# A change to a kernel

A Trainium2 kernel in Tile for eight cores. Each change is traced through the code before it is run; then its result is given, and at the end why.

## The inputs

From the reference program:

~~~python
kernel_name = 'mk_recurrent_d1_jaxref_r8_7c90e2'
~~~

The reference program's inputs, by name, type and shape, before any split over the cores:

~~~text
L0_attn_x: bfloat16 [4, 1024, 256]
L0_attn_q_w: bfloat16 [256, 256]
L0_attn_q_b: bfloat16 [256]
L0_attn_k_w: bfloat16 [256, 256]
L0_attn_k_b: bfloat16 [256]
L0_attn_v_w: bfloat16 [256, 256]
L0_attn_v_b: bfloat16 [256]
L0_attn_o_w: bfloat16 [256, 256]
L0_attn_o_b: bfloat16 [256]
L0_ffn_gate_w: bfloat16 [256, 8]
L0_ffn_fc1_w: bfloat16 [8, 256, 256]
L0_ffn_fc1_b: bfloat16 [8, 256]
L0_ffn_fc2_w: bfloat16 [8, 256, 256]
L0_ffn_fc2_b: bfloat16 [8, 256]
L0_ffn_alpha: bfloat16 [8]
~~~

## The kernel

This version passes the check below.

~~~python
from contextlib import ExitStack
import concourse.bass as bass
from concourse import mybir
F32 = mybir.dt.float32
BF16 = mybir.dt.bfloat16
U32 = mybir.dt.uint32
ACTF = mybir.ActivationFunctionType
ALU = mybir.AluOpType
ENG = mybir.EngineType
SHIFT = 38.0
EPS = 1e-5
def input_shard_spec():
    return {"L0_attn_x": (("core_a", "core_b"), None, None)}
def kernel(tc, ins, outs):
    nc = tc.nc
    out = outs[0]
    x = ins["L0_attn_x"]
    with ExitStack() as st:
        st.enter_context(nc.allow_low_precision(reason="bf16 operands, fp32 accumulation"))
        st.enter_context(nc.allow_non_contiguous_dma(reason="small bias loads"))
        sb = st.enter_context(tc.sbuf_pool(name="sb", bufs=1))
        wk = st.enter_context(tc.sbuf_pool(name="wk", bufs=2))
        pb = st.enter_context(tc.sbuf_pool(name="pb", bufs=3))
        big = st.enter_context(tc.psum_pool(name="big", bufs=3))
        sm = st.enter_context(tc.psum_pool(name="sm", bufs=1))
        dram = st.enter_context(tc.tile_pool(name="dr", bufs=1, space=bass.MemoryType.DRAM))
        st.enter_context(tc.manual_schedule(
            engines={ENG.PE, ENG.Activation, ENG.DVE, ENG.Pool}))
        xr = x[0].rearrange("(j p) d -> p j d", p=128)
        xa = sb.tile([128, 8, 256], BF16, name="xa")
        wnat = {n: sb.tile([128, 2, 256], BF16, name=f"w{n}n") for n in "qkvo"}
        qraw = sb.tile([1, 4, 4, 16], BF16, name="qraw")
        kraw = sb.tile([1, 4, 4, 16], BF16, name="kraw")
        vrow = sb.tile([1, 256], BF16, name="vrow")
        qrow = sb.tile([1, 4, 4, 32], BF16, name="qrow")
        krow = sb.tile([1, 4, 4, 32], BF16, name="krow")
        gwt = sb.tile([128, 2, 8], BF16, name="gwt")
        f1 = sb.tile([128, 8, 2, 256], BF16, name="f1")
        f2 = sb.tile([128, 8, 2, 256], BF16, name="f2")
        fb1 = sb.tile([128, 8, 2], BF16, name="fb1")
        alp = sb.tile([128, 8], BF16, name="alp")
        def load_x(eng, t):
            js = slice(2 * t, 2 * t + 2)
            eng.dma_start(out=xa[:, js, :], in_=xr[:, js, :])
        def load_w(eng, n):
            eng.dma_start(
                out=wnat[n][:],
                in_=ins[f"L0_attn_{n}_w"][:, :].rearrange("(c p) d -> p c d", p=128),
            )
        def load_f(eng, t_, n, e):
            eng.dma_start(
                out=t_[:, e : e + 4],
                in_=ins[f"L0_ffn_{n}_w"][e : e + 4].rearrange("e (c p) i -> p e c i", p=128),
            )
        load_x(nc.sync, 0)
        nc.scalar.dma_start(
            out=qraw[:], in_=ins["L0_attn_q_b"][:].rearrange("(o t g d) -> o t g d", o=1, t=4, g=4)
        )
        load_x(nc.sync, 1)
        nc.scalar.dma_start(
            out=kraw[:], in_=ins["L0_attn_k_b"][:].rearrange("(o t g d) -> o t g d", o=1, t=4, g=4)
        )
        load_w(nc.sync, "q")
        load_w(nc.scalar, "k")
        load_x(nc.sync, 2)
        load_x(nc.scalar, 3)
        load_w(nc.sync, "v")
        nc.scalar.dma_start(
            out=gwt[:], in_=ins["L0_ffn_gate_w"][:, :].rearrange("(c p) e -> p c e", p=128)
        )
        nc.scalar.dma_start(out=vrow[:], in_=ins["L0_attn_v_b"][:].partition_broadcast(1))
        every = sb.tile([128, 4, 8, 256], BF16, name="every")
        cc = st.enter_context(
            tc.collective(replica_groups=[list(range(8))], shared_outs=[every[:]], sems=3)
        )
        pid = nc.partition_id()
        h = pid % 2
        xo = sb.tile([128, 4, 256], BF16, name="xo")
        xor = x[0].rearrange("(t p h) d -> h p t d", t=4, p=128, h=2)
        nc.sync.dma_start(out=xo[:], in_=xor[bass.ds(h, 1)][0])
        load_f(nc.sync, f1, "fc1", 0)
        nc.sync.dma_start(
            out=fb1[:], in_=ins["L0_ffn_fc1_b"][:, :].rearrange("e (c p) -> p e c", p=128)
        )
        load_f(nc.sync, f1, "fc1", 4)
        nc.sync.dma_start(out=alp[:], in_=ins["L0_ffn_alpha"][:].partition_broadcast(128))
        load_w(nc.sync, "o")
        load_f(nc.sync, f2, "fc2", 0)
        load_f(nc.sync, f2, "fc2", 4)
        def iota(ap, pat, base=0, cm=0):
            nc.gpsimd.iota(ap, pat, base=base, channel_multiplier=cm,
                           allow_small_or_imprecise_dtypes=True)
        pidx = sb.tile([128, 1], F32, name="pidx")
        idc = sb.tile([128, 128], F32, name="idc")
        jlo = sb.tile([128, 128], F32, name="jlo")
        irow = sb.tile([1, 128], F32, name="irow")
        thr = sb.tile([128, 1], F32, name="thr")
        par = sb.tile([128, 8], F32, name="par")
        mhalf = sb.tile([128, 4], F32, name="mhalf")
        hsrc = sb.tile([128, 2], F32, name="hsrc")
        wqT = sb.tile([128, 2, 16, 32], BF16, name="wqT")
        wkT = sb.tile([128, 2, 16, 32], BF16, name="wkT")
        VA = sb.tile([128, 8, 16, 17], BF16, name="VA")
        ones = sb.tile([128, 128], BF16, name="ones")
        cmb = sb.tile([128, 4, 32], BF16, name="cmb")
        cT = sb.tile([128, 4, 128], BF16, name="cT")
        fb2 = sb.tile([128, 256], BF16, name="fb2")
        obr = sb.tile([128, 256], BF16, name="obr")
        PO = [sb.tile([128, 4, 4, 128], BF16, name=f"po{i}") for i in range(2)]
        one1 = sb.tile([1, 128], BF16, name="one1")
        e17r = sb.tile([1, 4, 32], BF16, name="e17r")
        e0r = sb.tile([1, 4, 32], BF16, name="e0r")
        ident = sb.tile([128, 128], BF16, name="ident")
        hv = sb.tile([128, 1], F32, name="hv")
        perm = sb.tile([128, 128], BF16, name="perm")
        jrow16 = sb.tile([1, 128], BF16, name="jrow16")
        irow16 = sb.tile([1, 128], BF16, name="irow16")
        mA = sb.tile([128, 2, 128], BF16, name="mA")
        mB = sb.tile([128, 2, 64], BF16, name="mB")
        iota(pidx[:], [[0, 1]], cm=1)
        iota(idc[:], [[1, 128]])
        iota(jlo[:, 0:64], [[2, 64]])
        iota(jlo[:, 64:128], [[2, 64]], base=1)
        nc.vector.memset(hsrc[:, 0:1], 0.0)
        nc.vector.memset(hsrc[:, 1:2], 1.0)
        nc.vector.memset(mhalf[:], -0.5)
        nc.vector.memset(qrow[:], 0.0)
        nc.vector.memset(krow[:], 0.0)
        nc.vector.memset(qrow[:, :, :, 0:1], 1.0)
        nc.vector.memset(krow[:, :, :, 17:18], 1.0)
        nc.vector.memset(wqT[:], 0.0)
        nc.vector.tensor_scalar(out=ident[:], in0=idc[:], scalar1=pidx[:], scalar2=None,
                                op0=ALU.is_equal)
        nc.gpsimd.memset(one1[:], 1.0)
        nc.gpsimd.memset(e17r[:], 0.0)
        nc.gpsimd.memset(e17r[:, :, 17:18], 1.0)
        nc.gpsimd.memset(e0r[:], 0.0)
        nc.gpsimd.memset(e0r[:, :, 0:1], -1.0)
        iota(irow[:], [[2, 128]])
        nc.gpsimd.memset(wkT[:], 0.0)
        def c_perm():
            nc.vector.tensor_copy(out=hv[:], in_=hsrc[:, bass.ds(h, 1)])
            nc.vector.tensor_scalar(out=jlo[:, 0:64], in0=jlo[:, 0:64], scalar1=hv[:],
                                    scalar2=None, op0=ALU.add)
            nc.vector.tensor_scalar(out=jlo[:, 64:128], in0=jlo[:, 64:128], scalar1=hv[:],
                                    scalar2=None, op0=ALU.subtract)
            nc.vector.tensor_scalar(out=perm[:], in0=jlo[:], scalar1=pidx[:], scalar2=None,
                                    op0=ALU.is_equal)
        def c_rows():
            nc.vector.tensor_copy(out=jrow16[:], in_=jlo[0:1, :])
            nc.vector.tensor_scalar(out=irow16[:], in0=irow[:], scalar1=hv[0:1, :], scalar2=None,
                                    op0=ALU.add)
            nc.vector.tensor_copy(out=qrow[:, :, :, 1:17], in_=qraw[:])
            nc.vector.tensor_scalar(out=krow[:, :, :, 1:17], in0=kraw[:], scalar1=0.25,
                                    scalar2=None, op0=ALU.mult)
        def mask_consts():
            for b in range(2):
                thb = sb.tile([128, 1], F32, name=f"thb{b}")
                nc.vector.tensor_scalar(out=thb[:], in0=thr[:], scalar1=2.0 * b, scalar2=hv[:],
                                        op0=ALU.add, op1=ALU.add)
                nc.vector.tensor_scalar(out=mB[:, b, :], in0=jlo[:, 0:64], scalar1=thb[:],
                                        scalar2=None, op0=ALU.is_equal)
                nc.vector.tensor_scalar(out=mA[:, b, :], in0=jlo[:], scalar1=thb[:],
                                        scalar2=-1.0e30, op0=ALU.is_gt, op1=ALU.mult)
        def pool1():
            for g in range(4):
                iota(thr[32 * g : 32 * g + 32, :], [[0, 1]], cm=4)
            nc.gpsimd.memset(VA[:, :, :, 0:1], 1.0)
        def pool2():
            nc.gpsimd.memset(PO[0][:, :, :, 0:64], 0.0)
            nc.gpsimd.memset(ones[:], 1.0)
            iota(par[:], [[1, 8]])
        def pool3():
            nc.gpsimd.memset(cmb[:], 0.0)
            nc.gpsimd.memset(cT[:], 0.0)
            nc.gpsimd.memset(fb2[:], 0.0)
            nc.gpsimd.dma_start(out=fb2[0:8, :], in_=ins["L0_ffn_fc2_b"][:, :])
            nc.gpsimd.memset(obr[:], 0.0)
            nc.gpsimd.dma_start(out=obr[0:1, :], in_=ins["L0_attn_o_b"][:].partition_broadcast(1))
            nc.gpsimd.memset(PO[1][:, :, :, 0:64], 0.0)
        CQ = sb.tile([128, 4, 128], F32, name="CQ")
        CK = sb.tile([128, 4, 128], F32, name="CK")
        def cq_ck():
            cp = big.tile([128, 2, 4, 128], F32, name="big", tag="big")
            for T in range(4):
                nc.tensor.matmul(out=cp[:, 0, T, :], lhsT=qrow[:, T].rearrange("o g d -> o (g d)"),
                                 rhs=one1[:], start=True, stop=False)
                nc.tensor.matmul(out=cp[:, 0, T, :], lhsT=e17r[:].rearrange("o g d -> o (g d)"),
                                 rhs=jrow16[:], start=False, stop=True)
                nc.tensor.matmul(out=cp[:, 1, T, :], lhsT=krow[:, T].rearrange("o g d -> o (g d)"),
                                 rhs=one1[:], start=True, stop=False)
                nc.tensor.matmul(out=cp[:, 1, T, :], lhsT=e0r[:].rearrange("o g d -> o (g d)"),
                                 rhs=irow16[:], start=False, stop=True)
            nc.scalar.activation(out=CQ[:], in_=cp[:, 0], func=ACTF.Copy)
            nc.scalar.activation(out=CK[:], in_=cp[:, 1], func=ACTF.Copy)
        wvT = sb.tile([128, 2, 256], BF16, name="wvT")
        woT = sb.tile([128, 2, 256], BF16, name="woT")
        def wtrans(n):
            tag = "mm" if n in "qv" else "oacc"
            ps = sm.tile([128, 2, 256], BF16, name=tag, tag=tag)
            for oc in range(2):
                for kc in range(2):
                    nc.tensor.transpose(
                        out=ps[:, kc, oc * 128 : (oc + 1) * 128],
                        in_=wnat[n][:, oc, kc * 128 : (kc + 1) * 128],
                        identity=ident[:],
                    )
            if n in "qk":
                nc.scalar.activation(
                    out=(wqT if n == "q" else wkT)[:, :, :, 1:17],
                    in_=ps[:].rearrange("p c (h d) -> p c h d", d=16),
                    func=ACTF.Copy, scale=1.0 if n == "q" else 0.25,
                )
            else:
                nc.scalar.activation(out=(wvT if n == "v" else woT)[:], in_=ps[:], func=ACTF.Copy)
        xn = sb.tile([128, 8, 256], BF16, name="xn")
        xnT = sb.tile([128, 2, 8, 128], BF16, name="xnT")
        QT = sb.tile([128, 4, 8, 128], BF16, name="QT")
        KT = sb.tile([128, 4, 4, 128], BF16, name="KT")
        lnb = {}
        def ln_stats(t):
            st6 = wk.tile([128, 2, 6], F32, name="st6")
            mv = wk.tile([128, 2, 2], F32, name="mv")
            rs = wk.tile([128, 2], F32, name="rs")
            for i in range(2):
                nc.vector.bn_stats(out=st6[:, i, :], in_=xa[:, 2 * t + i, :])
                nc.vector.bn_aggr(out=mv[:, i, :], in_=st6[:, i, :])
            nc.vector.tensor_scalar(out=rs[:], in0=mv[:, :, 1], scalar1=EPS, scalar2=None,
                                    op0=ALU.add)
            nc.gpsimd.tensor_tensor(out=rs[:], in0=rs[:], in1=mhalf[:, 0:2], op=ALU.pow)
            lnb[t] = (mv, rs)
        def ln_apply(t):
            mv, rs = lnb[t]
            for i in range(2):
                nc.vector.tensor_scalar(
                    out=xn[:, 2 * t + i, :], in0=xa[:, 2 * t + i, :], scalar1=mv[:, i, 0:1],
                    scalar2=rs[:, i : i + 1], op0=ALU.subtract, op1=ALU.mult,
                )
        def trans(t):
            ps = big.tile([128, 2, 2, 128], F32, name="big", tag="big")
            for kc in range(2):
                for i in range(2):
                    nc.tensor.matmul(
                        out=ps[:, kc, i, :], lhsT=xn[:, 2 * t + i, kc * 128 : (kc + 1) * 128],
                        rhs=perm[:], start=True, stop=True,
                    )
            nc.scalar.activation(out=xnT[:, :, 2 * t : 2 * t + 2, :], in_=ps[:], func=ACTF.Copy)
        qps = {}
        kvs = {}
        def q_mm(t):
            qp = qps[t] = big.tile([128, 4, 256], F32, name="big", tag="big")
            for T in range(4):
                for kc in range(2):
                    nc.tensor.matmul(
                        out=qp[:, T, :], lhsT=wqT[:, kc, 4 * T : 4 * T + 4, :],
                        rhs=xnT[:, kc, 2 * t : 2 * t + 2, :], start=kc == 0, stop=kc == 1,
                    )
        def q_ev(t):
            nc.vector.tensor_tensor(
                out=QT[:, :, 2 * t : 2 * t + 2, :],
                in0=qps[t][:].rearrange("p t (j c) -> p t j c", j=2),
                in1=CQ[:].unsqueeze(2).to_broadcast([128, 4, 2, 128]), op=ALU.add,
            )
        def kv_mm(t):
            kv = kvs[t] = big.tile([128, 2, 512], F32, name="big", tag="big")
            kp = kv[:, 0].rearrange("p (t c) -> p t c", t=4)
            for T in range(4):
                for kc in range(2):
                    nc.tensor.matmul(
                        out=kp[:, T, :], lhsT=wkT[:, kc, 4 * T : 4 * T + 4, :],
                        rhs=xnT[:, kc, 2 * t : 2 * t + 2, 0:64], start=kc == 0, stop=kc == 1,
                    )
            vp = kv[:, 1].rearrange("p (j c) -> p j c", j=2)
            for i in range(2):
                for kc in range(2):
                    nc.tensor.matmul(
                        out=vp[:, i, :], lhsT=xnT[:, kc, 2 * t + i, :], rhs=wvT[:, kc, :],
                        start=kc == 0, stop=False,
                    )
                nc.tensor.matmul(out=vp[:, i, :], lhsT=one1[:], rhs=vrow[:], start=False, stop=True)
        def k_ev(t):
            nc.vector.tensor_tensor(
                out=KT[:, :, t, :], in0=kvs[t][:, 0].rearrange("p (t c) -> p t c", t=4),
                in1=CK[:], op=ALU.add)
        def v_ev(t):
            nc.scalar.activation(
                out=VA[:, 2 * t : 2 * t + 2, :, 1:17],
                in_=kvs[t][:, 1].rearrange("p (j h d) -> p j h d", j=2, d=16), func=ACTF.Copy)
        xoT = sb.tile([128, 2, 512], BF16, name="xoT")
        G = sb.tile([128, 8, 512], BF16, name="G")
        fb1f = sb.tile([128, 8, 2], F32, name="fb1f")
        def router_pe():
            ps = big.tile([128, 2, 512], F32, name="big", tag="big")
            for kc in range(2):
                for J in range(8):
                    nc.tensor.matmul(
                        out=ps[:, kc, 64 * J : 64 * J + 64],
                        lhsT=xa[:, J, kc * 128 : (kc + 1) * 128], rhs=perm[:, 0:64],
                        start=True, stop=True)
            nc.scalar.activation(out=xoT[:], in_=ps[:], func=ACTF.Copy)
        def router_lg():
            lgp = sm.tile([128, 5, 8], F32, name="mm", tag="mm")
            for t in range(4):
                for kc in range(2):
                    nc.tensor.matmul(out=lgp[:, t, :], lhsT=xoT[:, kc, 128 * t : 128 * t + 128],
                                     rhs=gwt[:, kc, :], start=kc == 0, stop=kc == 1)
            for kc in range(2):
                nc.tensor.matmul(out=lgp[:, 4, :], lhsT=ones[:], rhs=gwt[:, kc, :],
                                 start=kc == 0, stop=kc == 1)
            return lgp
        def router_dve(lgp):
            nc.vector.tensor_copy(out=fb1f[:], in_=fb1[:])
            st2 = sb.tile([128, 4, 6], F32, name="st2")
            mv2 = sb.tile([128, 4, 2], F32, name="mv2")
            rs2 = sb.tile([128, 4], F32, name="rs2")
            for t in range(4):
                nc.vector.bn_stats(out=st2[:, t, :], in_=xo[:, t, :])
                nc.vector.bn_aggr(out=mv2[:, t, :], in_=st2[:, t, :])
            nc.vector.tensor_scalar(out=rs2[:], in0=mv2[:, :, 1], scalar1=EPS, scalar2=None,
                                    op0=ALU.add)
            nc.gpsimd.tensor_tensor(out=rs2[:], in0=rs2[:], in1=mhalf[:], op=ALU.pow)
            gs = sb.tile([128, 8], F32, name="gs")
            nc.vector.tensor_copy(out=gs[:], in_=lgp[:, 4, :])
            lg = sb.tile([128, 4, 8], F32, name="lg")
            nmg = sb.tile([128, 4, 8], F32, name="nmg")
            bc = [128, 4, 8]
            nc.vector.tensor_tensor(out=nmg[:], in0=gs[:].unsqueeze(1).to_broadcast(bc),
                                    in1=mv2[:, :, 0:1].to_broadcast(bc), op=ALU.mult)
            nc.vector.tensor_tensor(out=lg[:], in0=lgp[:, 0:4, :], in1=nmg[:], op=ALU.subtract)
            nc.vector.tensor_tensor(out=lg[:], in0=lg[:],
                                    in1=rs2[:].unsqueeze(2).to_broadcast(bc), op=ALU.mult)
            mx = sb.tile([128, 4, 8], F32, name="mx")
            mi = sb.tile([128, 4, 8], U32, name="mi")
            for t in range(4):
                nc.vector.max(out=mx[:, t, :], in_=lg[:, t, :])
                nc.vector.max_index(out=mi[:, t, :], in_max=mx[:, t, :], in_values=lg[:, t, :])
            mif = sb.tile([128, 4, 2], F32, name="mif")
            nc.vector.tensor_copy(out=mif[:], in_=mi[:, :, 0:2])
            dl = sb.tile([128, 4], F32, name="dl")
            ex = sb.tile([128, 4], F32, name="ex")
            w12 = sb.tile([128, 4, 2], F32, name="w12")
            nc.vector.tensor_tensor(out=dl[:], in0=mx[:, :, 1], in1=mx[:, :, 0], op=ALU.subtract)
            return lg, mif, dl, ex, w12, bc
        def router_exp(r):
            nc.scalar.activation(out=r[3][:], in_=r[2][:], func=ACTF.Exp)
        def router_dve2(r):
            lg, mif, dl, ex, w12, bc = r
            nc.vector.tensor_scalar(out=dl[:], in0=ex[:], scalar1=1.0, scalar2=None, op0=ALU.add)
            nc.vector.reciprocal(out=w12[:, :, 0], in_=dl[:])
            nc.vector.tensor_tensor(out=w12[:, :, 1], in0=ex[:], in1=w12[:, :, 0], op=ALU.mult)
            oh = sb.tile([128, 4, 2, 8], F32, name="oh")
            bc4 = [128, 4, 2, 8]
            nc.vector.tensor_tensor(
                out=oh[:], in0=par[:].unsqueeze(1).unsqueeze(1).to_broadcast(bc4),
                in1=mif[:].unsqueeze(3).to_broadcast(bc4), op=ALU.is_equal)
            nc.vector.tensor_tensor(out=oh[:], in0=oh[:],
                                    in1=w12[:].unsqueeze(3).to_broadcast(bc4), op=ALU.mult)
            nc.vector.tensor_tensor(out=lg[:], in0=oh[:, :, 0, :], in1=oh[:, :, 1, :], op=ALU.add)
            nc.vector.tensor_tensor(out=cmb[:, :, 0:8], in0=lg[:],
                                    in1=alp[:].unsqueeze(1).to_broadcast(bc), op=ALU.mult)
        def router_out():
            cps = sm.tile([32, 4, 128], BF16, name="mm", tag="mm")
            for t in range(4):
                nc.tensor.transpose(out=cps[:, t, :], in_=cmb[:, t, :], identity=ident[:])
            nc.vector.tensor_copy(out=cT[0:32], in_=cps[:])
            cd = dram.tile([8, 512], BF16, name="cd")
            nc.sync.dma_start(out=cd[:], in_=cT[0:8].rearrange("p t c -> p (t c)"))
            for e in range(0, 8, 4):
                nc.sync.dma_start(out=G[:, e : e + 4], in_=cd[e : e + 4, :].partition_broadcast(128))
        hT = sb.tile([128, 8, 2, 512], BF16, name="hT")
        def ffn1(e):
            hp = big.tile([128, 2, 512], F32, name="big", tag="big")
            for ic in range(2):
                for kc in range(2):
                    nc.tensor.matmul(
                        out=hp[:, ic, :], lhsT=f1[:, e, kc, ic * 128 : (ic + 1) * 128],
                        rhs=xnT[:, kc, :, 0:64], start=kc == 0, stop=kc == 1,
                    )
            for ic in range(2):
                nc.scalar.activation(out=hT[:, e, ic, :], in_=hp[:, ic, :], func=ACTF.Gelu,
                                     bias=fb1f[:, e, ic : ic + 1])
            nc.vector.tensor_tensor(
                out=hT[:, e], in0=hT[:, e], in1=G[:, e].unsqueeze(1).to_broadcast([128, 2, 512]),
                op=ALU.mult)
        gt = sb.tile([128, 4, 256], F32, name="gt")
        def ffn2(a):
            box = {}
            def first(i):
                if i == 0:
                    box["fp"] = sm.tile([128, 2, 256], F32, name="mm", tag="mm")
                nc.tensor.matmul(out=box["fp"][:, i, :], lhsT=cT[:, 2 * a + i, :], rhs=fb2[:],
                                 start=i == 0, stop=False, skip_group_check=True)
            def mid(i, e, ic):
                c = 128 * (2 * a + i)
                nc.tensor.matmul(
                    out=box["fp"][:, i, :], lhsT=hT[:, e, ic, c : c + 128], rhs=f2[:, e, ic, :],
                    start=False, stop=e == 7 and ic == 1, skip_group_check=True)
            def last():
                th = wk.tile([128, 2, 256], F32, name="th")
                nc.scalar.activation(out=th[:], in_=box["fp"][:], func=ACTF.Tanh, scale=0.5)
                nc.vector.scalar_tensor_tensor(out=gt[:, 2 * a : 2 * a + 2, :], in0=th[:],
                                               scalar=1.0, in1=box["fp"][:], op0=ALU.add,
                                               op1=ALU.mult)
            l = [lambda i=i: first(i) for i in range(2)]
            for e in range(8):
                for ic in range(2):
                    for i in range(2):
                        l.append(lambda i=i, e=e, ic=ic: mid(i, e, ic))
            l.append(last)
            return l
        oaccs = {}
        Ps = {}
        aTs = {}
        def qk_exp(t, J):
            imm = float(128 * J - 256 * t) - SHIFT
            odd = J == 2 * t + 1
            w = 64 if odd else 128
            lo = 128 - w
            P = PO[t % 2] if odd else pb.tile([128, 4, 4, 128], BF16, name="P")
            Ps[t, J] = P
            for gp in range(2):
                s = big.tile([128, 2, 512], F32, name="big", tag="big")
                for T in range(4):
                    for g2 in range(2):
                        g = 2 * gp + g2
                        nc.tensor.matmul(
                            out=s[:, g2, T * w : T * w + w],
                            lhsT=QT[32 * g : 32 * g + 32, T, J, :],
                            rhs=KT[32 * g : 32 * g + 32, T, t, lo:128],
                            start=T == 0, stop=T == 3 and J < 2 * t,
                            tile_position=(32 * g, 0), skip_group_check=True,
                        )
                if J >= 2 * t:
                    for b in range(2):
                        for g2 in range(2):
                            g = 2 * gp + g2
                            nc.tensor.matmul(
                                out=s[:, g2, 0 : 4 * w].rearrange(
                                    "p (t c) -> p t c", t=4)[:, :, 0:64],
                                lhsT=mA[32 * g : 32 * g + 32, b, :],
                                rhs=mB[32 * g : 32 * g + 32, b, :].unsqueeze(1).to_broadcast(
                                    [32, 4, 64]),
                                start=False, stop=b == 1,
                                tile_position=(32 * g, 0), skip_group_check=True,
                            )
                nc.scalar.activation(
                    out=P[:, 2 * gp : 2 * gp + 2, :, lo:128],
                    in_=s[:, :, 0 : 4 * w].rearrange("p g (t c) -> p g t c", t=4),
                    func=ACTF.Exp, bias=imm)
        def pv(t, J):
            if J == 0:
                oaccs[t] = sm.tile([128, 16, 17], F32, name="oacc", tag="oacc")
            P = Ps.pop((t, J))
            for T in range(4):
                for g in range(4):
                    hd = 4 * T + g
                    nc.tensor.matmul(
                        out=oaccs[t][:, hd, :], lhsT=P[:, g, T, :], rhs=VA[:, J, hd, :],
                        start=J == 0 and hd == 0, stop=J == 2 * t + 1, skip_group_check=True)
        def norm(t):
            oacc = oaccs[t]
            rc = wk.tile([128, 16, 1], F32, name="rc")
            nc.vector.reciprocal(out=rc[:], in_=oacc[:, :, 0:1])
            at = wk.tile([128, 16, 16], BF16, name="at")
            nc.vector.tensor_tensor(out=at[:], in0=oacc[:, :, 1:17],
                                    in1=rc[:].to_broadcast([128, 16, 16]), op=ALU.mult)
            return at
        def trans_o(t, at):
            aps = sm.tile([128, 2, 128], BF16, name="mm", tag="mm")
            atf = at[:].rearrange("p h d -> p (h d)")
            for kc in range(2):
                nc.tensor.transpose(out=aps[:, kc, :], in_=atf[:, kc * 128 : (kc + 1) * 128],
                                    identity=ident[:])
            aTs[t] = sb.tile([128, 2, 128], BF16, name=f"aT{t}")
            nc.vector.tensor_copy(out=aTs[t][:], in_=aps[:])
        def final(t, n, k):
            sp = sm.tile([128, n, 256], F32, name="mm", tag="mm")
            for i in range(n):
                nc.tensor.matmul(out=sp[:, i, :], lhsT=ones[:], rhs=obr[:], start=i == 0,
                                 stop=False, skip_group_check=True)
                for kc in range(2):
                    nc.tensor.matmul(out=sp[:, i, :], lhsT=aTs[t + i][:, kc, :], rhs=woT[:, kc, :],
                                     start=False, stop=kc == 1, skip_group_check=True)
            ts = slice(t, t + n)
            v = wk.tile([128, n, 256], F32, name="v")
            nc.vector.scalar_tensor_tensor(out=v[:], in0=gt[:, ts, :], scalar=0.5, in1=sp[:],
                                           op0=ALU.mult, op1=ALU.mult)
            ot = sb.tile([128, n, 256], BF16, name=f"ot{t}")
            nc.vector.tensor_tensor(out=ot[:], in0=v[:], in1=xo[:, ts, :], op=ALU.add)
            ev = every[:, ts] if n == 1 else every[:, ts].rearrange("p t r d -> p r t d")
            src = ot[:, 0, :] if n == 1 else ot[:]
            inc = 0
            for i in range(n):
                inc += cc.remote_dma_broadcast_einops(
                    every[:, t + i], ot[:, i, :], remote_sem=cc.sems[k],
                    repeat="R p f -> S p R f")
            cc.wait_inc(cc.sems[k], inc, acquire=[every[:, ts]])
            orr = out[:, :, :].rearrange("b (t p h) d -> t p b (h d)", t=4, p=128, h=2)
            for i in range(n):
                nc.sync.dma_start(
                    out=orr[t + i], in_=every[:, t + i].rearrange("p (b h) d -> p b (h d)", h=2))
        c_perm()
        wtrans("q")
        ln_stats(0)
        c_rows()
        cq_ck()
        wtrans("k")
        pool1()
        ln_stats(1)
        ln_apply(0)
        trans(0)
        ln_stats(2)
        wtrans("v")
        pool2()
        q_mm(0)
        ln_apply(1)
        router_pe()
        kv_mm(0)
        mask_consts()
        trans(1)
        q_ev(0)
        v_ev(0)
        ln_stats(3)
        q_mm(1)
        k_ev(0)
        ln_apply(2)
        qk_exp(0, 0)
        kv_mm(1)
        q_ev(1)
        trans(2)
        ln_apply(3)
        qk_exp(0, 1)
        k_ev(1)
        v_ev(1)
        lgp = router_lg()
        pool3()
        pv(0, 0)
        q_mm(2)
        rr = router_dve(lgp)
        qk_exp(1, 0)
        q_ev(2)
        kv_mm(2)
        trans(3)
        pv(0, 1)
        qk_exp(1, 1)
        k_ev(2)
        v_ev(2)
        at = norm(0)
        router_exp(rr)
        router_dve2(rr)
        pv(1, 0)
        q_mm(3)
        router_out()
        qk_exp(1, 2)
        q_ev(3)
        pv(1, 1)
        trans_o(0, at)
        kv_mm(3)
        qk_exp(1, 3)
        k_ev(3)
        v_ev(3)
        pv(1, 2)
        ffn1(0)
        pv(1, 3)
        at = norm(1)
        ffn1(1)
        ffn1(2)
        trans_o(1, at)
        wtrans("o")
        for e in range(3, 8):
            ffn1(e)
        units = [(2, J) for J in range(6)] + [(3, J) for J in range(8)]
        fa, fb = ffn2(0), ffn2(1)
        prev = None
        for k, (t, J) in enumerate(units):
            qk_exp(t, J)
            if prev is not None:
                pv(*prev)
                if prev == (2, 5):
                    at = norm(2)
            for _ in range(9):
                if k < 4 and fa:
                    fa.pop(0)()
                elif 8 <= k < 13 and fb:
                    fb.pop(0)()
            if k == 5:
                final(0, 2, 0)
            if k == 7:
                trans_o(2, at)
            if k == 13:
                final(2, 1, 1)
            prev = (t, J)
        pv(*prev)
        at = norm(3)
        trans_o(3, at)
        final(3, 1, 2)
~~~

## The check

Each version is built for the chip and then run in the instruction-level simulator with its race detector on. The run must end, and the outputs must be finite and agree with the reference within bounds. A version can fail by a data race, a semaphore race, a deadlock, NaN or inf, wrong values, a read of memory that it has not written, or a refusal by the build. The simulator fills memory that was never written with NaN and refuses most reads of bytes that still belong to an earlier tile. Tile gives a tile its slot at its first write; tiles of one tag take their slots in the order in which the code first writes them, while other ready work may be reordered; a deadlock over slots is found when the kernel is built.

## Change 1, to the kernel above

~~~diff
--- before.py
+++ after.py
@@ -121,6 +121,8 @@
         iota(idc[:], [[1, 128]])
         iota(jlo[:, 0:64], [[2, 64]])
         iota(jlo[:, 64:128], [[2, 64]], base=1)
+        warmt = sb.tile([128, 512], BF16, name="warmt")
+        nc.vector.memset(warmt[:], 0.0)
         nc.vector.memset(hsrc[:, 0:1], 0.0)
         nc.vector.memset(hsrc[:, 1:2], 1.0)
         nc.vector.memset(mhalf[:], -0.5)
@@ -286,6 +288,11 @@
             nc.scalar.activation(
                 out=VA[:, 2 * t : 2 * t + 2, :, 1:17],
                 in_=kvs[t][:, 1].rearrange("p (j h d) -> p j h d", j=2, d=16), func=ACTF.Copy)
+        def warm(n):
+            wp = big.tile([128, 2, 512], F32, name="big", tag="big")
+            for i in range(n):
+                nc.tensor.matmul(out=wp[:, 0, :], lhsT=warmt[:, 0:128], rhs=warmt[:],
+                                 start=True, stop=True)
         xoT = sb.tile([128, 2, 512], BF16, name="xoT")
         G = sb.tile([128, 8, 512], BF16, name="G")
         fb1f = sb.tile([128, 8, 2], F32, name="fb1f")
@@ -324,9 +331,12 @@
             lg = sb.tile([128, 4, 8], F32, name="lg")
             nmg = sb.tile([128, 4, 8], F32, name="nmg")
             bc = [128, 4, 8]
-            nc.vector.tensor_tensor(out=nmg[:], in0=gs[:].unsqueeze(1).to_broadcast(bc),
+            nc.gpsimd.tensor_tensor(out=nmg[:], in0=gs[:].unsqueeze(1).to_broadcast(bc),
                                     in1=mv2[:, :, 0:1].to_broadcast(bc), op=ALU.mult)
             nc.vector.tensor_tensor(out=lg[:], in0=lgp[:, 0:4, :], in1=nmg[:], op=ALU.subtract)
+            return lg, rs2, bc
+        def router_dve1(r):
+            lg, rs2, bc = r
             nc.vector.tensor_tensor(out=lg[:], in0=lg[:],
                                     in1=rs2[:].unsqueeze(2).to_broadcast(bc), op=ALU.mult)
             mx = sb.tile([128, 4, 8], F32, name="mx")
@@ -339,24 +349,24 @@
             dl = sb.tile([128, 4], F32, name="dl")
             ex = sb.tile([128, 4], F32, name="ex")
             w12 = sb.tile([128, 4, 2], F32, name="w12")
-            nc.vector.tensor_tensor(out=dl[:], in0=mx[:, :, 1], in1=mx[:, :, 0], op=ALU.subtract)
-            return lg, mif, dl, ex, w12, bc
-        def router_exp(r):
-            nc.scalar.activation(out=r[3][:], in_=r[2][:], func=ACTF.Exp)
-        def router_dve2(r):
-            lg, mif, dl, ex, w12, bc = r
-            nc.vector.tensor_scalar(out=dl[:], in0=ex[:], scalar1=1.0, scalar2=None, op0=ALU.add)
-            nc.vector.reciprocal(out=w12[:, :, 0], in_=dl[:])
-            nc.vector.tensor_tensor(out=w12[:, :, 1], in0=ex[:], in1=w12[:, :, 0], op=ALU.mult)
+            nc.gpsimd.tensor_tensor(out=dl[:], in0=mx[:, :, 1], in1=mx[:, :, 0], op=ALU.subtract)
             oh = sb.tile([128, 4, 2, 8], F32, name="oh")
             bc4 = [128, 4, 2, 8]
             nc.vector.tensor_tensor(
                 out=oh[:], in0=par[:].unsqueeze(1).unsqueeze(1).to_broadcast(bc4),
                 in1=mif[:].unsqueeze(3).to_broadcast(bc4), op=ALU.is_equal)
-            nc.vector.tensor_tensor(out=oh[:], in0=oh[:],
+            return lg, oh, dl, ex, w12, bc, bc4
+        def router_exp(r):
+            nc.scalar.activation(out=r[3][:], in_=r[2][:], func=ACTF.Exp)
+        def router_dve2(r):
+            lg, oh, dl, ex, w12, bc, bc4 = r
+            nc.gpsimd.tensor_scalar(out=dl[:], in0=ex[:], scalar1=1.0, scalar2=None, op0=ALU.add)
+            nc.vector.reciprocal(out=w12[:, :, 0], in_=dl[:])
+            nc.gpsimd.tensor_tensor(out=w12[:, :, 1], in0=ex[:], in1=w12[:, :, 0], op=ALU.mult)
+            nc.gpsimd.tensor_tensor(out=oh[:], in0=oh[:],
                                     in1=w12[:].unsqueeze(3).to_broadcast(bc4), op=ALU.mult)
-            nc.vector.tensor_tensor(out=lg[:], in0=oh[:, :, 0, :], in1=oh[:, :, 1, :], op=ALU.add)
-            nc.vector.tensor_tensor(out=cmb[:, :, 0:8], in0=lg[:],
+            nc.gpsimd.tensor_tensor(out=lg[:], in0=oh[:, :, 0, :], in1=oh[:, :, 1, :], op=ALU.add)
+            nc.gpsimd.tensor_tensor(out=cmb[:, :, 0:8], in0=lg[:],
                                     in1=alp[:].unsqueeze(1).to_broadcast(bc), op=ALU.mult)
         def router_out():
             cps = sm.tile([32, 4, 128], BF16, name="mm", tag="mm")
@@ -499,75 +509,79 @@
             for i in range(n):
                 nc.sync.dma_start(
                     out=orr[t + i], in_=every[:, t + i].rearrange("p (b h) d -> p b (h d)", h=2))
+        warm(7)
         c_perm()
         wtrans("q")
         ln_stats(0)
         c_rows()
+        wtrans("k")
         cq_ck()
-        wtrans("k")
         pool1()
         ln_stats(1)
         ln_apply(0)
+        wtrans("v")
         trans(0)
         ln_stats(2)
-        wtrans("v")
-        pool2()
+        ln_apply(1)
         q_mm(0)
-        ln_apply(1)
         router_pe()
         kv_mm(0)
-        mask_consts()
         trans(1)
         q_ev(0)
+        k_ev(0)
         v_ev(0)
+        pool2()
         ln_stats(3)
+        ln_apply(2)
         q_mm(1)
-        k_ev(0)
-        ln_apply(2)
+        kv_mm(1)
+        trans(2)
+        mask_consts()
+        q_ev(1)
+        ln_apply(3)
         qk_exp(0, 0)
-        kv_mm(1)
-        q_ev(1)
-        trans(2)
-        ln_apply(3)
-        qk_exp(0, 1)
         k_ev(1)
         v_ev(1)
+        q_mm(2)
+        trans(3)
         lgp = router_lg()
+        qk_exp(0, 1)
         pool3()
+        kv_mm(2)
+        q_ev(2)
+        rr = router_dve(lgp)
+        k_ev(2)
         pv(0, 0)
-        q_mm(2)
-        rr = router_dve(lgp)
         qk_exp(1, 0)
-        q_ev(2)
-        kv_mm(2)
-        trans(3)
+        v_ev(2)
+        q_mm(3)
         pv(0, 1)
         qk_exp(1, 1)
-        k_ev(2)
-        v_ev(2)
         at = norm(0)
+        q_ev(3)
+        rr = router_dve1(rr)
+        kv_mm(3)
+        pv(1, 0)
+        qk_exp(1, 2)
         router_exp(rr)
-        router_dve2(rr)
-        pv(1, 0)
-        q_mm(3)
-        router_out()
-        qk_exp(1, 2)
-        q_ev(3)
-        pv(1, 1)
-        trans_o(0, at)
-        kv_mm(3)
-        qk_exp(1, 3)
         k_ev(3)
         v_ev(3)
+        trans_o(0, at)
+        pv(1, 1)
+        qk_exp(1, 3)
+        router_dve2(rr)
+        ffn1(0)
         pv(1, 2)
-        ffn1(0)
+        ffn1(1)
+        router_out()
         pv(1, 3)
         at = norm(1)
-        ffn1(1)
         ffn1(2)
+        ffn1(3)
         trans_o(1, at)
+        ffn1(4)
         wtrans("o")
-        for e in range(3, 8):
+        for e in range(5, 8):
             ffn1(e)
         units = [(2, J) for J in range(6)] + [(3, J) for J in range(8)]
         fa, fb = ffn2(0), ffn2(1)
~~~

### Trace

**1. The diff, hunk by hunk.**
- Hunk 1 adds `warmt` [128,512] BF16 in SBUF (1,024 bytes per partition), set to zero on Vector.
- Hunk 2 adds `warm(n)`: one `big` tile `wp`, with `n` matmuls into `wp[:, 0, :]`.
- Hunk 3 moves the `nmg` product to GpSimd and splits `router_dve`, with `router_dve1(r)` taking `lg, rs2, bc`.
- Hunk 4 moves `dl`, `w12[:, :, 1]`, the `oh` product, the `lg` sum and `cmb` to GpSimd. The `is_equal` that makes `oh` moves ahead of the exponential.
- Hunk 5 adds `warm(7)` and reorders the calls: `wtrans`, `pool2`, `mask_consts`, the evacuations, the `ffn1` calls and `router_out`. Tags touched: `big` (3 slots of 2 banks), `mm` and `oacc` (1 slot each). Buffers touched: `G`, `cmb`, `cT`, `hT`, `PO`, `thr`, `mA`, `mB`, `ones`, `par`.
- The bodies of `ffn1` and `router_out` have no changed lines after the `cmb` line.

**2. `warm(7)`.** `nc.vector.memset(warmt[:], 0.0)` precedes the matmuls in the code, so Tile has a writer to order them behind. The operands are [128,128] and [128,512] BF16; the output is 512 fp32, or 2,048 bytes, exactly one bank. Each matmul has `start=True, stop=True`, so all seven overwrite. Nothing reads `wp`; its slot is returned after the seventh matmul. Bank total: 3×2 + 1 + 1 = 8, unchanged.

**3. The GpSimd moves: is any operand in PSUM?** The Trainium skill (PSUM page) states that GpSimd cannot touch PSUM.
- `nmg` reads `gs` and `mv2`, both `sb` tiles; `gs` was copied out of `lgp[:, 4, :]` by Vector.
- `lg` minus `nmg`, which reads `lgp[:, 0:4, :]`, stays on `nc.vector`.
- `mx`, `dl`, `ex`, `w12`, `oh`, `lg`, `alp` and `cmb` are all SBUF.

Every moved operand is therefore legal by memory. The tuples match too: `router_dve` returns `lg, rs2, bc`, and `router_dve1` returns seven names with `dl` and `ex` at indices 2 and 3, which `router_exp` uses.

**4. `mm` and `oacc` slots in the new order.** The `mm` tiles run: wtrans q, wtrans v, `lgp`, `aps` of `trans_o(0)`, `cps`, `aps` of `trans_o(1)`. The last read of `lgp` is the `lg` subtraction in `router_dve`, ahead of `trans_o(0)`. `cps` is read by `tensor_copy(out=cT[0:32], ...)` before `trans_o(1)`. The `oacc` tiles run: wtrans k, `oaccs[0]`, `oaccs[1]`, wtrans o. `norm(0)` comes before `pv(1, 0)`, and `norm(1)` before `wtrans("o")`. Each holder's last reader precedes the next first write, so one slot suffices.

**5. `big` slots: can PE wait on itself?** Take `q_mm(0)`, `router_pe()`, `kv_mm(0)`, `trans(1)`. The first three fill three slots and `trans(1)` needs one back. The router tile is read by a ScalarE copy issued before anything that depends on `trans(1)`, so it frees.

Middle: `q_mm(1)`, `kv_mm(1)`, `trans(2)`, then `qk_exp(0, 0)` with two `s` tiles. `q_ev(1)` frees one slot and the `trans(2)` copy another; `kvs[1]` stays held, and the two `s` tiles drain through ScalarE `Exp` before `v_ev(1)`.

Late: `q_mm(3)` is held across `qk_exp(1, 1)` until `q_ev(3)`. On Vector before it stand `k_ev(2)` and `norm(0)`, the latter needing `pv(0, 1)`, which PE issues after `q_mm(3)` without needing `q3`'s slot. The two remaining slots cycle through `Exp`. No cycle appears here.

**6. Moved constants.**
- `mask_consts()` reads `thr` (written in `pool1`) and `hv` (`c_perm`); it stands before `qk_exp(0, 0)`, the first reader of `mA` and `mB`.
- `pool2()` writes `ones` before `router_lg()`, `PO[0]`'s zero half before `qk_exp(0, 1)` and `pv(0, 1)`, and `par` before `router_dve1`.
- `pool3()` clears `cmb` and `PO[1]` before `router_dve2` and `qk_exp(1, 3)`.
- `k_ev(0)` and `q_ev(0)` precede `qk_exp(0, 0)`; `k_ev(1)` precedes `qk_exp(1, 0)`; `v_ev(1)` precedes `pv(1, 2)`.

All of these have their writer first.

**7. The `ffn1` calls against `router_out`.** The new sequence is `router_dve2(rr)`, `ffn1(0)`, `pv(1, 2)`, `ffn1(1)`, `router_out()`. In the old sequence `router_out()` stood before `qk_exp(1, 2)`, well ahead of `ffn1(0)`. What does `ffn1(0)` read?
- `f1[:, 0]`: loaded at the start.
- `xnT[:, kc, :, 0:64]`: all four `trans` calls are earlier.
- `fb1f`: written in `router_dve`.
- `in1=G[:, e].unsqueeze(1).to_broadcast([128, 2, 512])`: a read of `G[:, 0]` on Vector.

**8. Who writes `G` before that read?** `G = sb.tile([128, 8, 512], ...)` only names the tile. The only writes printed are in `router_out`: `nc.sync.dma_start(out=G[:, e : e + 4], in_=cd[e : e + 4, :]...)` for `e` = 0 and 4. No memset of `G` exists. In the code's order the read by `ffn1(0)` of `G[:, 0]` and the read by `ffn1(1)` of `G[:, 1]` both come before the first write.

**9. Could Tile's scheduling rescue it?** Tile records a read-after-write edge only to a write already traced. At `ffn1(0)` there is none, so the later DMA gets a write-after-read edge instead and is held behind the multiply. Vector is also in the manually scheduled set, and its `tensor_copy` of `cps` into `cT`, from which `G` is made, comes after both multiplies in the code. So `G[:, 0]` and `G[:, 1]` are read unwritten on every schedule. Trip `e` = 2 and later follow `router_out` and are sound.

**10. Which form does it take?** `G` is a tile whose first access is a read, while a slot is given at the first write. The multiply therefore reads bytes that were never written as `G`: NaN fill, or memory not yet this tile's. NaN in `hT[:, 0]` would only be a consequence of that read. The edges form no cycle: the `G` write waits on the multiplies, and these wait on nothing `router_out` makes.

**11. Weighing.** The slot order, the GpSimd operands and the moved constants close. The one fault found is certain on every schedule: `ffn1(0)` and `ffn1(1)` multiply by `G` before `router_out()` fills it. The forecast is a failure by a read of memory that was never written, with a NaN report or a build refusal of the same read as the less likely forms.

Verdict before the run: it reads memory that it has not written, or goes out of bounds (chance of passing: 3 in 100).

### Result

The version read memory that it had not written, or went out of bounds.

~~~text
concourse.bass_interp.WorkerFailure: Worker process crashed during simulation: 1 (exit code 1), 2 (exit code 1), 3 (exit code 1), 4 (exit code 1), 5 (exit code 1), 6 (exit code 1), 7 (exit code 1), 8 (exit code 1)
Worker 1 raised RuntimeError: Attempt to read data for sbuf tensor G_218 (id: 61) accessed memory that's uninitialized
(The other workers' errors are in this exception's `raised`, and on stderr.)
~~~

## Trying a fix

Steps 7 to 9 found this fault. The message's `G_218` is the tile `G`, uninitialized because both of its DMAs stand in `router_out()`. A repair must put that call after `router_dve2(rr)`, which makes `cmb`, and before `ffn1(0)`; this covers `ffn1(1)` too.

~~~diff
--- before.py
+++ after.py
@@ -571,8 +571,8 @@
         qk_exp(1, 3)
         router_dve2(rr)
+        router_out()
         ffn1(0)
         pv(1, 2)
         ffn1(1)
-        router_out()
         pv(1, 3)
         at = norm(1)
~~~

Both writes of `G` are now traced before the first multiply, so every `ffn1` waits for its half. The `mm` order stays `trans_o(0)`, `cps`, `trans_o(1)`, and `router_out()` takes no `big` slot. The transposes wait for `cmb` from GpSimd, which needs only the earlier `router_exp(rr)` and Vector work, so no cycle forms. The remaining risk is a later fault hidden by the crash; it appears small. Chance of passing: 91 in 100.

The patched version passed the check.

The run confirms the order and shows no second fault; the patched version was not run on a chip. The patch cures the fault. It gives up the change's overlap of `ffn1(0)`, `pv(1, 2)` and `ffn1(1)` with the wait for `cmb`, since the PE transposes now stand first. "A repair must put that call" is too strong: only the multiply has to follow `G`'s writes. "Needs only" omits `alp`'s DMA and Pool's `par`.

## Why change 1 failed

Rule, from the code and the message: a read takes what earlier instructions wrote, and Tile can order it only behind writes already traced. Before the change, `router_out()` preceded `qk_exp(1, 2)` and so `ffn1(0)`, which protected the same multiply.

A chip would be harmed too (not run): `hT` of experts 0 and 1 would be scaled by leftover bytes and never rescaled.

The trace in hindsight. The forecast was right. Steps 7 and 8 decided it, and step 9 closed the escape through Tile's scheduling; all three hold.

The message settles the doubt left in steps 10 and 11 about the form: a read of uninitialized memory, found in simulation, neither a NaN report nor a build refusal. Since the simulation started, the build found no slot deadlock, which agrees with steps 4 and 5. The trace named no second fault, and the patched version, which keeps the rest of the change, passed.

To carry over. When calls that emit instructions are reordered, list every tile each moved or overtaking body reads, and find its first writer in the new order; here `ffn1` held a read of `G` that `router_out()` had not yet filled.
